# Attention stage: values projection and its PSUM evacuation moved later in the step, from the scalar engine to the vector engine, with PE and vector orders rearranged around it

A Trainium2 kernel in raw Bass, reviewed for correctness before it was run.

## The reference

~~~python
import numpy as np
import jax
import jax.numpy as jnp
def _softmax(x, axis=-1):
    return jax.nn.softmax(x, axis=axis)
def _gelu(x):
    return jax.nn.gelu(x, approximate=True)
def _silu(x):
    return jax.nn.silu(x)
def _sigmoid(x):
    return jax.nn.sigmoid(x)
def _layernorm(x, axis=-1, eps=1e-05):
    m = jnp.mean(x, axis=axis, keepdims=True)
    v = jnp.var(x, axis=axis, keepdims=True)
    return (x - m) / jnp.sqrt(v + eps)
def _scatter_add(tgt, idx, src, axis=0):
    return tgt.at[idx].add(src)
def _segment_sum(src, seg, n):
    return jax.ops.segment_sum(src, seg, n)
kernel_name = 'mk_early_fusion_d1_tok_img768_r4_749f57'
def setup_inputs(seed: int=0):
    np.random.seed(seed)
    _w = jnp.asarray
    def _rec_inputs():
        import jax
        import jax.numpy as jnp
        _rk = jax.random.key(seed)
        x = 7.57192e-06 + 1.00007 * jax.random.normal(jax.random.fold_in(_rk, 1), (64, 3, 224, 224), jnp.float32)
        txt = 1.59752e-10 + 0.999997 * jax.random.normal(jax.random.fold_in(_rk, 2), (64, 32, 192), jnp.float32)
        return (x, txt)
    x, txt = _rec_inputs()
    def _L0_tok_setup():
        import jax, jax.numpy as jnp
        import numpy as np
        IMG, P, C, E = (224, 16, 3, 192)
        OFFSETS = [(0, 4), (4, 0), (0, -4), (-4, 0)]
        NSHIFT = 1 + len(OFFSETS)
        D = P * P * C * NSHIFT
        LN_EPS = 1e-05
        def _shifted(x, dx, dy):
            y = jnp.roll(x, shift=(dx, dy), axis=(2, 3))
            if dx > 0:
                y = y.at[:, :, :dx, :].set(0.0)
            elif dx < 0:
                y = y.at[:, :, dx:, :].set(0.0)
            if dy > 0:
                y = y.at[:, :, :, :dy].set(0.0)
            elif dy < 0:
                y = y.at[:, :, :, dy:].set(0.0)
            return y
        key = jax.random.key(seed)
        k1, k2 = jax.random.split(key)
        x = jax.random.normal(k1, (64, C, IMG, IMG), dtype=jnp.float32)
        proj_w = jax.random.normal(k2, (E, D), dtype=jnp.float32) * 0.02
        proj_b = jnp.zeros((E,), dtype=jnp.float32)
        gamma = jnp.ones((E,), dtype=jnp.float32)
        beta = jnp.zeros((E,), dtype=jnp.float32)
        return {'x': x, 'proj_w': proj_w, 'proj_b': proj_b, 'gamma': gamma, 'beta': beta}
    _L0_tok_all = _L0_tok_setup()
    _L0_tok_in = {k: v for k, v in _L0_tok_all.items() if k in ('proj_w', 'proj_b', 'gamma', 'beta')}
    del _L0_tok_all
    def _L0_attn_setup():
        import jax, jax.numpy as jnp
        import numpy as np
        DIM = 192
        NUM_HEADS = 12
        HEAD_DIM = DIM // NUM_HEADS
        SCALE = HEAD_DIM ** (-0.5)
        B, N = (4, 512)
        key = jax.random.key(seed)
        k1, k2, k3, k4 = jax.random.split(key, 4)
        x = jax.random.normal(k1, (B, N, DIM), dtype=jnp.float32)
        Wq = jax.random.normal(k2, (DIM, DIM), dtype=jnp.float32) * DIM ** (-0.5)
        Wkv = jax.random.normal(k3, (2 * DIM, DIM), dtype=jnp.float32) * DIM ** (-0.5)
        Wproj = jax.random.normal(k4, (DIM, DIM), dtype=jnp.float32) * DIM ** (-0.5)
        return {'x': x, 'Wq': Wq, 'Wkv': Wkv, 'Wproj': Wproj}
    _L0_attn_all = _L0_attn_setup()
    _L0_attn_in = {k: v for k, v in _L0_attn_all.items() if k in ('Wq', 'Wkv', 'Wproj')}
    del _L0_attn_all
    def _L0_ffn_setup():
        import jax, jax.numpy as jnp
        import numpy as np
        B, S, H, D, E = (4, 512, 192, 256, 8)
        TOP_K = 2
        EPS = 1e-08
        LN_EPS = 1e-05
        def _gelu(t):
            return jax.nn.gelu(t, approximate=False)
        def _layer_norm(t, gamma, beta):
            mu = jnp.mean(t, axis=-1, keepdims=True)
            var = jnp.mean(jnp.square(t - mu), axis=-1, keepdims=True)
            return (t - mu) * jax.lax.rsqrt(var + LN_EPS) * gamma + beta
        key = jax.random.key(seed)
        ks = jax.random.split(key, 8)
        x = jax.random.normal(ks[0], (B, S, H), dtype=jnp.float32)
        w1 = jax.random.normal(ks[1], (H, H // 2), dtype=jnp.float32) * 0.02
        b1 = jnp.zeros((H // 2,), dtype=jnp.float32)
        w2 = jax.random.normal(ks[2], (H // 2, E), dtype=jnp.float32) * 0.02
        b2 = jnp.zeros((E,), dtype=jnp.float32)
        a_dn = float(np.sqrt(6.0 / (H + D)))
        a_up = float(np.sqrt(6.0 / (D + H)))
        down_w = jax.random.uniform(ks[3], (E, H, D), dtype=jnp.float32, minval=-a_dn, maxval=a_dn)
        down_b = jnp.zeros((E, D), dtype=jnp.float32)
        up_w = jax.random.uniform(ks[4], (E, D, H), dtype=jnp.float32, minval=-a_up, maxval=a_up)
        gamma = jnp.ones((H,), dtype=jnp.float32)
        beta = jnp.zeros((H,), dtype=jnp.float32)
        return {'x': x, 'w1': w1, 'b1': b1, 'w2': w2, 'b2': b2, 'down_w': down_w, 'down_b': down_b, 'up_w': up_w, 'gamma': gamma, 'beta': beta}
    _L0_ffn_all = _L0_ffn_setup()
    _L0_ffn_in = {k: v for k, v in _L0_ffn_all.items() if k in ('w1', 'b1', 'w2', 'b2', 'down_w', 'down_b', 'up_w', 'gamma', 'beta')}
    del _L0_ffn_all
    return {'x': x, 'txt': txt, 'L0_tok_proj_w': _L0_tok_in['proj_w'], 'L0_tok_proj_b': _L0_tok_in['proj_b'], 'L0_tok_gamma': _L0_tok_in['gamma'], 'L0_tok_beta': _L0_tok_in['beta'], 'L0_attn_Wq': _L0_attn_in['Wq'], 'L0_attn_Wkv': _L0_attn_in['Wkv'], 'L0_attn_Wproj': _L0_attn_in['Wproj'], 'L0_ffn_w1': _L0_ffn_in['w1'], 'L0_ffn_b1': _L0_ffn_in['b1'], 'L0_ffn_w2': _L0_ffn_in['w2'], 'L0_ffn_b2': _L0_ffn_in['b2'], 'L0_ffn_down_w': _L0_ffn_in['down_w'], 'L0_ffn_down_b': _L0_ffn_in['down_b'], 'L0_ffn_up_w': _L0_ffn_in['up_w'], 'L0_ffn_gamma': _L0_ffn_in['gamma'], 'L0_ffn_beta': _L0_ffn_in['beta']}
def reference(x, txt, L0_tok_proj_w, L0_tok_proj_b, L0_tok_gamma, L0_tok_beta, L0_attn_Wq, L0_attn_Wkv, L0_attn_Wproj, L0_ffn_w1, L0_ffn_b1, L0_ffn_w2, L0_ffn_b2, L0_ffn_down_w, L0_ffn_down_b, L0_ffn_up_w, L0_ffn_gamma, L0_ffn_beta):
    import jax
    import jax.numpy as jnp
    def _L0_tok_ref(x, proj_w, proj_b, gamma, beta):
        import jax, jax.numpy as jnp
        import numpy as np
        IMG, P, C, E = (224, 16, 3, 192)
        OFFSETS = [(0, 4), (4, 0), (0, -4), (-4, 0)]
        NSHIFT = 1 + len(OFFSETS)
        D = P * P * C * NSHIFT
        LN_EPS = 1e-05
        def _shifted(x, dx, dy):
            y = jnp.roll(x, shift=(dx, dy), axis=(2, 3))
            if dx > 0:
                y = y.at[:, :, :dx, :].set(0.0)
            elif dx < 0:
                y = y.at[:, :, dx:, :].set(0.0)
            if dy > 0:
                y = y.at[:, :, :, :dy].set(0.0)
            elif dy < 0:
                y = y.at[:, :, :, dy:].set(0.0)
            return y
        B = x.shape[0]
        gh = IMG // P
        stacked = jnp.concatenate([x] + [_shifted(x, dx, dy) for dx, dy in OFFSETS], axis=1)
        patches = stacked.reshape(B, C * NSHIFT, gh, P, gh, P)
        patches = patches.transpose(0, 2, 4, 3, 5, 1)
        patches = patches.reshape(B, gh * gh, D)
        h = jnp.einsum('bnd,ed->bne', patches, proj_w) + proj_b
        mu = jnp.mean(h, axis=-1, keepdims=True)
        var = jnp.var(h, axis=-1, keepdims=True)
        out = (h - mu) * jax.lax.rsqrt(var + LN_EPS) * gamma + beta
        return out
    def _L0_attn_ref(x, Wq, Wkv, Wproj):
        import jax, jax.numpy as jnp
        import numpy as np
        DIM = 192
        NUM_HEADS = 12
        HEAD_DIM = DIM // NUM_HEADS
        SCALE = HEAD_DIM ** (-0.5)
        B, N = (4, 512)
        b, n, c = x.shape
        h, d = (NUM_HEADS, HEAD_DIM)
        q = (x @ Wq.T).reshape(b, n, h, d)
        kv = (x @ Wkv.T).reshape(b, n, h, 2 * d)
        k, v = (kv[..., :d], kv[..., d:])
        attn = jnp.einsum('bnhd,bmhd->bhnm', q, k) * SCALE
        neg_inf = jnp.finfo(attn.dtype).min
        attn = attn.at[..., 1:, 0].set(neg_inf)
        attn = jax.nn.softmax(attn, axis=-1)
        out = jnp.einsum('bhnm,bmhd->bnhd', attn, v).reshape(b, n, c)
        out = out @ Wproj.T
        return out
    def _L0_ffn_ref(x, w1, b1, w2, b2, down_w, down_b, up_w, gamma, beta):
        import jax, jax.numpy as jnp
        import numpy as np
        B, S, H, D, E = (4, 512, 192, 256, 8)
        TOP_K = 2
        EPS = 1e-08
        LN_EPS = 1e-05
        def _gelu(t):
            return jax.nn.gelu(t, approximate=False)
        def _layer_norm(t, gamma, beta):
            mu = jnp.mean(t, axis=-1, keepdims=True)
            var = jnp.mean(jnp.square(t - mu), axis=-1, keepdims=True)
            return (t - mu) * jax.lax.rsqrt(var + LN_EPS) * gamma + beta
        logits = _gelu(x @ w1 + b1) @ w2 + b2
        routing = jax.nn.softmax(logits, axis=-1)
        topv, topi = jax.lax.top_k(routing, TOP_K)
        sparse = jnp.sum(jax.nn.one_hot(topi, E, dtype=routing.dtype) * topv[..., None], axis=-2)
        sparse = sparse / (jnp.sum(sparse, axis=-1, keepdims=True) + EPS)
        z = _gelu(jnp.einsum('bsh,ehd->bsed', x, down_w) + down_b)
        expert_out = jnp.einsum('bsed,edh->bseh', z, up_w)
        moe_out = jnp.einsum('bseh,bse->bsh', expert_out, sparse)
        return _layer_norm(x + moe_out, gamma, beta)
    h = _L0_tok_ref(x, L0_tok_proj_w, L0_tok_proj_b, L0_tok_gamma, L0_tok_beta)
    h = jnp.concatenate([h, txt], axis=1)
    h = h + _L0_attn_ref(_layernorm(h, axis=-1), L0_attn_Wq, L0_attn_Wkv, L0_attn_Wproj)
    h = h + _L0_ffn_ref(_layernorm(h, axis=-1), L0_ffn_w1, L0_ffn_b1, L0_ffn_w2, L0_ffn_b2, L0_ffn_down_w, L0_ffn_down_b, L0_ffn_up_w, L0_ffn_gamma, L0_ffn_beta)
    return h
_drawn_inputs = setup_inputs
def setup_inputs(seed=0):
    import zlib
    import numpy as np
    out = dict(_drawn_inputs(seed))
    spreads = {'L0_tok_proj_b': (0.0, 0.1),
     'L0_tok_gamma': (1.0, 0.2),
     'L0_tok_beta': (0.0, 0.1),
     'L0_ffn_b1': (0.0, 0.1),
     'L0_ffn_b2': (0.0, 0.1),
     'L0_ffn_down_b': (0.0, 0.355),
     'L0_ffn_gamma': (1.0, 0.2),
     'L0_ffn_beta': (0.0, 0.1)}
    factors = {}
    for name, (base, spread) in spreads.items():
        noise = np.random.default_rng([zlib.crc32(name.encode()), seed]).standard_normal(out[name].shape)
        drawn = base * np.exp(spread * noise) if base else spread * noise
        out[name] = jnp.asarray(drawn.astype(out[name].dtype))
    for name, factor in factors.items():
        out[name] = (out[name] * factor).astype(out[name].dtype)
    return out
~~~

## The kernel before

This version passed the check below.

Parts that the change does not touch are left out, as marked.

~~~python
from contextlib import ExitStack
import concourse.bass as bass
from concourse import mybir
ALU = mybir.AluOpType
ACT = mybir.ActivationFunctionType
AX = mybir.AxisListType
F32 = mybir.dt.float32
F32R = mybir.dt.float32r
P = 128
E = 192
EW = 256
HEADS, HD = 12, 16
PAIRS = HEADS // 2
GRID = 14
NP = GRID * GRID
TXT = 32
PT, TT = NP // 2, TXT // 2
TOK = PT + TT
N = 2 * TOK
KC, KH = 6, 6
LN_EPS = 1e-5
GATE_EPS = 1e-8
SCALE = HD ** -0.5
MASKED = -(2.0 ** 100)
EXPERTS, DFF = 8, 256
MT = EXPERTS * DFF // P
W1N = E // 2
def at_least(eng, sem, count):
    if not isinstance(count, int) or count > 0:
        eng.wait_ge(sem, count)
class Image:
    def __init__(self, jj, k, B):
        self.n = 4 * jj + k
        self.half = 2 * jj + k // 2
        self.par, self.quad = k % 2, k % 4
        self.live = not isinstance(self.n, int) or 0 <= self.n < B
def run_steps(eng, B, step):
    def peeled(i):
        step(lambda d: Image(0, i + d, B))
    for i in range(4):
        peeled(i)
    with eng.Fori(1, B // 4 - 1) as jj:
        for q in range(4):
            step(lambda d: Image(jj, q + d, B))
    for i in range(B - 4, B + 2):
        peeled(i)
def stage_attention(nc, B, x_k, txt, w_center, w_halo, tok_b, tok_g, tok_beta, wqk, wv, wproj,
                    ident_d, aug_d, h1_d):
    with ExitStack() as ctx:
        def sb(name, shape, dt=F32):
            return ctx.enter_context(nc.sbuf_tensor(name, shape, dt))
        def psum(name, shape):
            return ctx.enter_context(nc.psum_tensor(name, shape, F32))
        def sem(name):
            return ctx.enter_context(nc.semaphore(name))
# ... lines 56 to 75 left out
        xn = [sb(f"xn{b}", [TOK, 2, EW]) for b in range(2)]
        v = [sb(f"v{b}", [TOK, 2, HEADS, 32]) for b in range(2)]
        q_aug = [sb(f"q_aug{b}", [P, PAIRS, N], F32R) for b in range(2)]
        k_aug = [[sb(f"k_aug{b}{e}", [P, PAIRS, N], F32R) for e in range(2)] for b in range(2)]
# ... lines 80 to 89 left out
        maxes = sb("maxes", [TOK, 2, 2, PAIRS])
        neg_max = sb("neg_max", [HEADS, N], F32R)
        o_t = sb("o_t", [P, 3, N])
        o_n = sb("o_n", [TOK, 2, EW])
        r_sum = sb("r_sum", [TOK, 2, HEADS, 1])
        h1 = sb("h1", [TOK, 2, E])
        ps_s = psum("ps_s", [P, 4, 512])
        ps_tok = psum("ps_tok", [P, 512])
        ps_t = psum("ps_t", [P, 512])
        ps_a = psum("ps_a", [P, 512])
        ps_b = psum("ps_b", [P, 512])
        names = """w_load const_ready w_split w_sum
            x_shift tok_done tok_biased stats1 rstd1 centred h_ready stats2 rstd2 xn_once xn_ready
            xn_turned xh_ready xl_ready qk_done qh_ready ql_ready qk_low v_done v_ready
            aug_stored max_scores max_read max_turned max_ready exp_scores exp_done
            av_done ot_ready o_tokens recip o_once o_ready o_turned oh_ready ol_ready proj_done h1_ready sums chain zeroed
# ... lines 106 to 112 left out
        X_DMAS, Q_DMAS = 5, 8
# ... lines 114 to 117 left out
        def _(sp):
# ... lines 119 to 140 left out
            def load_image(im):
                i, b = im.n, im.par
                at_least(sp, s["tok_done"], i - 1)
                src = x_k[i]
# ... lines 145 to 152 left out
            def load_text(im):
                at_least(sp, s["h1_ready"], im.n - 3)
                sp.dma_start(h[im.quad][PT:TOK, :, :], txt[im.n].rearrange("(t p) e -> p t e", p=TT)
                             ).then_inc(txt_in[im.par], 16)
            def store_qk(im):
                i, b = im.n, im.par
                sp.wait_ge(s["qh_ready"], 2 * i + 2)
                sp.wait_ge(s["ql_ready"], 2 * i + 2)
# ... lines 161 to 163 left out
            def load_qk(im):
                b = im.par
                sp.wait_ge(s["aug_stored"], 64 * (im.n + 1))
                for e in range(2):
# ... lines 168 to 172 left out
            def place_max(im):
                b = im.par
                sp.wait_ge(s["max_ready"], im.n + 1)
                for e in range(2):
# ... lines 177 to 188 left out
            sp.wait_ge(s["zeroed"], 1)
            load_image(Image(0, 0, B))
            load_text(Image(0, 0, B))
            load_image(Image(0, 1, B))
            def step(at):
                if at(2).live:
# ... lines 195 to 207 left out
        W_TOTAL = (1 + 1 + 4 + 1 + 3 + 9 + 8 + 8) * 16
# ... lines 209 to 222 left out
                pool.wait_ge(s["ln_chain"], 2 * i + 1)
                nc.gpsimd.tensor_tensor(rstd[0:PT, 0:2], var_eps[0:PT, 0:2], neg_half[0:PT, :], ALU.pow
                                        ).then_inc(s["rstd1"], 1)
            def root2(i):
                pool.wait_ge(s["stats2"], i + 1)
                nc.gpsimd.tensor_tensor(var_eps[:, 2:4], mv[:, 2:4, 1], eps[0:TOK, 0:2], ALU.add
                                        ).then_inc(s["ln_chain"], 1)
                pool.wait_ge(s["ln_chain"], 2 * i + 2)
                nc.gpsimd.tensor_tensor(rstd[:, 2:4], var_eps[:, 2:4], neg_half[0:TOK, :], ALU.pow
                                        ).then_inc(s["rstd2"], 1)
            def tokens(i, j, b):
                root1(i)
                root2(i)
            pool.wait_ge(s["zeroed"], 1)
            tokens(0, 0, 0)
            tokens(1, 0, 1)
            with pool.Fori(1, B // 2) as j:
                for b in range(2):
                    tokens(2 * j + b, j, b)
        @block.scalar
        def _(act):
            def high(dst, src, sem_name):
                nc.scalar.copy(dst, src).then_inc(s[sem_name], 1)
            def shift(im):
                i, b = im.n, im.par
                act.wait_ge(x_in[b], 16 * X_DMAS * (im.half + 1))
                at_least(act, s["tok_done"], i - 1)
                g = GRID
                nc.scalar.copy(xk[b][:, 6, :, 0:g - 1], xk[b][:, 0, :, 1:g])
                nc.scalar.copy(xk[b][0:64, 7, :, 0:g - 1], xk[b][0:64, 1, :, 1:g])
                nc.scalar.copy(xk[b][64:P, 7, :, 1:g], xk[b][64:P, 4, :, 0:g - 1])
                nc.scalar.copy(xk[b][:, 8, :, 1:g], xk[b][:, 5, :, 0:g - 1]).then_inc(s["x_shift"], 1)
            def inputs(im):
                i = im.n
                act.wait_ge(s["xn_turned"], i + 1)
                at_least(act, s["v_done"], i)
                high(x_h[:], ps_t[:, 0:2 * N].rearrange("p (a n) -> p a n", a=2), "xh_ready")
                at_least(act, s["aug_stored"], 64 * i)
                act.wait_ge(s["qk_done"], 2 * i + 1)
                high(qk_c[:, 0:2, 0, :], ps_a[0:96, 0:2 * N].rearrange("p (a n) -> p a n", a=2), "qh_ready")
                act.wait_ge(s["qk_done"], 2 * i + 2)
                high(qk_c[:, 2:4, 1, :], ps_b[0:96, 0:2 * N].rearrange("p (a n) -> p a n", a=2), "qh_ready")
                act.wait_ge(s["v_done"], i + 1)
                nc.scalar.copy(v[im.par][:, :, :, 0:HD],
                               ps_t[0:TOK, 0:2 * E].rearrange("p (t h d) -> p t h d", t=2, h=HEADS)
                               ).then_inc(s["v_ready"], 1)
            def weights(im, before):
                i = im.n
                act.wait_ge(s["max_turned"], i + 1)
                if before.live:
                    act.wait_ge(max_in[before.par], 32 * (before.half + 1))
                nc.scalar.activation(neg_max[:], ps_b[0:HEADS, 0:N], ACT.Copy, scale=-1.0).then_inc(s["max_ready"], 1)
                for g in range(6):
                    act.wait_ge(s["exp_scores"], 6 * i + g + 1)
                    t, pp = g % 2, 2 * (g // 2)
                    nc.scalar.activation(probs[:, t, pp:pp + 2], scores(g % 2), ACT.Exp, scale=SCALE
                                         ).then_inc(s["exp_done"], 1)
                act.wait_ge(s["av_done"], i + 1)
                at_least(act, s["o_tokens"], i)
                nc.scalar.copy(o_t[:, 0:2], ps_a[:, 0:2 * N].rearrange("p (a n) -> p a n", a=2))
                nc.scalar.copy(o_t[:, 2], ps_b[:, 0:N]).then_inc(s["ot_ready"], 1)
            def outputs(im):
                i = im.n
                act.wait_ge(s["o_turned"], i + 1)
                at_least(act, s["proj_done"], i)
                high(o_h[:], ps_t[:, 0:2 * N].rearrange("p (a n) -> p a n", a=2), "oh_ready")
            shift(Image(0, 0, B))
            shift(Image(0, 1, B))
            act.wait_ge(s["w_load"], W_TOTAL)
            high(wqk_h[:], wqk_f[:], "w_split")
            high(wv_h[:], wv_f[:], "w_split")
            high(wp_h[:], wp_f[:], "w_split")
            def step(at):
                if at(0).live:
                    inputs(at(0))
                if at(-2).live:
                    outputs(at(-2))
                if at(2).live:
                    shift(at(2))
                if at(-1).live:
                    weights(at(-1), at(-2))
            run_steps(act, B, step)
        @block.tensor
        def _(pe):
            def contract(out, lhs, rhs):
                for n, (a, c) in enumerate(zip(lhs, rhs)):
                    mm = pe.matmul(out, a, c, start=(n == 0), stop=(n == len(lhs) - 1))
                return mm
# ... lines 311 to 314 left out
            def project_patches(im, start, stop):
                i, b = im.n, im.par
                if start == 0:
                    pe.wait_ge(x_in[b], 16 * X_DMAS * (im.half + 1))
# ... lines 319 to 334 left out
            def turn_tokens(im):
                pe.wait_ge(s["xn_ready"], im.n + 1)
                at_least(pe, s["v_ready"], im.n)
                turn(xn[im.par], ps_t).then_inc(s["xn_turned"], 1)
            def queries_keys(i, half):
                if half == 0:
# ... lines 341 to 348 left out
                mm.then_inc(s["qk_done"], 1)
            def values(i):
                for t in range(2):
                    mm = contract(ps_t[0:TOK, t * E:(t + 1) * E],
                                  act_parts(x_h, x_l, slice(t * TOK, (t + 1) * TOK)),
                                  w_parts(wv_h, wv_l, slice(0, E)))
                mm.then_inc(s["v_done"], 1)
            def max_scores(im, groups):
                i, b = im.n, im.par
                for g in groups:
                    t, pp = g // 3, 2 * (g % 3)
                    if g == 0:
                        pe.wait_ge(q_in[b], 16 * Q_DMAS * (im.half + 1))
                    if g < 2:
                        at_least(pe, s["exp_done"], 6 * (i - 1) + g + 5)
                    else:
                        pe.wait_ge(s["max_read"], 6 * i + g - 1)
                    for a in range(2):
                        for e in range(2):
                            mm = pe.matmul(ps_s[0:TOK, 2 * (g % 2) + a, e * N:(e + 1) * N],
                                           q_aug[b][:, pp + a, t * TOK:(t + 1) * TOK],
                                           k_aug[b][e][:, pp + a, :], start=True, stop=True)
                    mm.then_inc(s["max_scores"], 1)
            def turn_max(i):
                pe.wait_ge(s["max_read"], 6 * i + 6)
                for t in range(2):
                    mm = pe.transpose(ps_b[0:HEADS, t * TOK:(t + 1) * TOK],
                                      maxes[:, t].rearrange("p e a -> p (e a)"), ident[0:TOK, 0:TOK])
                mm.then_inc(s["max_turned"], 1)
            def key_scores(i, b, g):
                t, pp = g % 2, 2 * (g // 2)
                if g >= 2:
                    pe.wait_ge(s["exp_done"], 6 * i + g - 1)
                for a in range(2):
                    for e in range(2):
                        mm = pe.matmul(ps_s[0:TOK, 2 * (g % 2) + a, e * N:(e + 1) * N],
                                       k_aug[b][e][:, pp + a, t * TOK:(t + 1) * TOK],
                                       q_aug[b][:, pp + a, :], start=True, stop=True)
                mm.then_inc(s["exp_scores"], 1)
            def attend(i, b, n):
                pe.wait_ge(s["exp_done"], 6 * i + 2 * n + 2)
                if n == 0:
                    pe.wait_ge(s["v_ready"], i + 1)
                    at_least(pe, s["h1_ready"], i)
                if n == 2:
                    pe.wait_ge(s["max_ready"], i + 1)
                dst = (ps_a[:, 0:N], ps_a[:, N:2 * N], ps_b[:, 0:N])[n]
                for k in range(2):
                    for q in range(4):
                        mm = pe.matmul(dst[32 * q:32 * q + 32], v[b][:, k, 4 * n + q, :],
                                       probs[:, k, 2 * n + q // 2, q % 2, :],
                                       start=(k == 0), stop=(k == 1))
                if n == 2:
                    mm.then_inc(s["av_done"], 1)
            def output_tokens(i):
                pe.wait_ge(s["ot_ready"], i + 1)
                for t in range(2):
                    for n in range(3):
                        mm = pe.transpose((ps_a, ps_b)[t][0:TOK, n * P:(n + 1) * P],
                                          o_t[:, n, t * TOK:(t + 1) * TOK], ident[:, :])
                mm.then_inc(s["o_tokens"], 1)
            def turn_output(i, values_read):
                pe.wait_ge(s["o_ready"], i + 1)
                pe.wait_ge(s["v_ready"], values_read)
                turn(o_n, ps_t).then_inc(s["o_turned"], 1)
            def project_output(i):
                pe.wait_ge(s["oh_ready"], i + 1)
                pe.wait_ge(s["ol_ready"], i + 1)
                for t in range(2):
                    mm = contract(ps_a[0:TOK, t * E:(t + 1) * E],
                                  act_parts(o_h, o_l, slice(t * TOK, (t + 1) * TOK)),
                                  w_parts(wp_h, wp_l, slice(0, E)))
                mm.then_inc(s["proj_done"], 1)
            def step(at):
                new, scored, done, ahead = at(0), at(-1), at(-2), at(1)
                def patches(start, stop):
                    if ahead.live:
                        project_patches(ahead, start, stop)
                def maxima(*groups):
                    if scored.live:
                        max_scores(scored, groups)
                if new.live:
                    turn_tokens(new)
                maxima(2)
                if done.live:
                    output_tokens(done.n)
                patches(0, 8)
                if new.live:
                    queries_keys(new.n, 0)
                maxima(3)
                if new.live:
                    queries_keys(new.n, 1)
                maxima(4)
                if new.live:
                    values(new.n)
                maxima(5)
                if done.live:
                    turn_output(done.n, new.n + 1 if new.live else B)
                patches(8, 14)
                if new.live and (done.live or scored.live):
                    pe.wait_ge(s["ql_ready"], 2 * new.n + 2)
                if done.live:
                    project_output(done.n)
                if scored.live:
                    turn_max(scored.n)
                patches(14, 24)
                if scored.live:
                    i, b = scored.n, scored.par
                    pe.wait_ge(max_in[b], 32 * (scored.half + 1))
                    for g in range(4):
                        key_scores(i, b, g)
                    attend(i, b, 0)
                    key_scores(i, b, 4)
                    key_scores(i, b, 5)
                    attend(i, b, 1)
                if new.live:
                    max_scores(new, (0, 1))
                if scored.live:
                    attend(i, b, 2)
            pe.wait_ge(s["sums"], 4)
            project_patches(Image(0, 0, B), 0, 24)
            pe.wait_ge(s["w_split"], 6)
            run_steps(pe, B, step)
        @block.vector
        def _(dve):
            for b in range(2):
                nc.vector.memset(xk[b][:, KC:KC + KH].rearrange("p t a c -> p (t a c)"), 0.0)
                for e in range(2):
                    nc.vector.memset(k_aug[b][e][:].rearrange("p a n -> p (a n)").bitcast(F32), 0.0
                                     ).then_inc(s["const_ready"], 1)
                nc.vector.memset(q_aug[b][:].rearrange("p a n -> p (a n)").bitcast(F32), 0.0)
                nc.vector.memset(v[b][:].rearrange("p t h d -> p (t h d)"), 1.0)
            nc.vector.memset(low_half[0:64, :], 0.0)
            nc.vector.memset(low_half[64:P, :], -1.0)
            nc.vector.memset(eps[:], LN_EPS)
            nc.vector.memset(neg_half[:], -0.5).then_inc(s["zeroed"], 1)
            dve.wait_ge(s["w_load"], W_TOTAL)
            for n in range(4):
                at_least(dve, s["sums"], n)
                nc.vector.tensor_tensor(w_tok[:, 0:KC, :], w_tok[:, 0:KC, :], w_add[:, n], ALU.add
                                        ).then_inc(s["sums"], 1)
            dve.wait_ge(s["w_split"], 3)
            for f, hi, lo in ((wqk_f, wqk_h, wqk_l), (wv_f, wv_h, wv_l), (wp_f, wp_h, wp_l)):
                nc.vector.tensor_tensor(lo[:], f[:], hi[:].bitcast(F32), ALU.subtract).then_inc(s["w_split"], 1)
            def moments(src, rows, k):
                for t in range(2):
                    nc.vector.bn_stats(stats[0:rows, k + t, :], src[0:rows, t, :]).then_inc(s["chain"], 1)
            def tokens(im):
                i, q = im.n, im.quad
                dve.wait_ge(s["tok_done"], i + 1)
                nc.vector.tensor_tensor(h_pre[0:PT], ps_tok[0:PT, 0:2 * E].rearrange("p (t e) -> p t e", t=2),
                                        tokb[0:PT].unsqueeze(1).broadcast_to([PT, 2, E]), ALU.add
                                        ).then_inc(s["tok_biased"], 1)
                dve.wait_ge(s["tok_biased"], i + 1)
                moments(h_pre, PT, 0)
                dve.wait_ge(s["chain"], 4 * i + 2)
                nc.vector.memset(wait_pad[:, 0:1], 0.0)
                for t in range(2):
                    ins = nc.vector.bn_aggr(mv[0:PT, t, :], stats[0:PT, t, :])
                ins.then_inc(s["stats1"], 1)
                dve.wait_ge(s["stats1"], i + 1)
                for t in range(2):
                    ins = nc.vector.scalar_tensor_tensor(h_gam[0:PT, t, :], h_pre[0:PT, t, :], mv[0:PT, t, 0:1],
                                                         tokg[0:PT, :], ALU.subtract, ALU.mult)
                ins.then_inc(s["centred"], 1)
                dve.wait_ge(s["centred"], i + 1)
                dve.wait_ge(s["rstd1"], i + 1)
                for t in range(2):
                    ins = nc.vector.scalar_tensor_tensor(h[q][0:PT, t, :], h_gam[0:PT, t, :], rstd[0:PT, t:t + 1],
                                                         tokbeta[0:PT, :], ALU.mult, ALU.add)
                ins.then_inc(s["h_ready"], 1)
            def norm2(im):
                i, b, q = im.n, im.par, im.quad
                dve.wait_ge(s["h_ready"], i + 1)
                dve.wait_ge(txt_in[b], 16 * (im.half + 1))
                moments(h[q], TOK, 2)
                dve.wait_ge(s["chain"], 4 * i + 4)
                nc.vector.memset(wait_pad[:, 0:1], 0.0)
                for t in range(2):
                    ins = nc.vector.bn_aggr(mv[:, 2 + t, :], stats[:, 2 + t, :])
                ins.then_inc(s["stats2"], 1)
                dve.wait_ge(s["rstd2"], i + 1)
                at_least(dve, s["xn_turned"], i - 1)
                for t in range(2):
                    ins = nc.vector.tensor_scalar(xn[b][:, t, 0:E], h[q][:, t, :], mv[:, 2 + t, 0:1],
                                                  rstd[:, 2 + t:3 + t], ALU.subtract, ALU.mult)
                ins.then_inc(s["xn_once"], 1)
                dve.wait_ge(s["xn_once"], i + 1)
                nc.vector.tensor_copy(xn[b][:, :, E:EW], xn[b][:, :, P:E]).then_inc(s["xn_ready"], 1)
            def low_parts(src, hi, lo, sem_name):
                nc.vector.tensor_tensor(lo[:, 0, :], src[:, 0:N], hi[:, 0, :].bitcast(F32), ALU.subtract)
                nc.vector.scalar_tensor_tensor(lo[:, 1, :], hi[:, 1, :].bitcast(F32), low_half[:, 0:1],
                                               src[:, N:2 * N], ALU.mult, ALU.add).then_inc(s[sem_name], 1)
            def low_tokens(i):
                dve.wait_ge(s["xh_ready"], i + 1)
                at_least(dve, s["v_done"], i)
                low_parts(ps_t, x_h, x_l, "xl_ready")
            def low_qk(i, m):
                ps, slot = ((ps_a, 1), (ps_b, 0))[m]
                dve.wait_ge(s["qh_ready"], 2 * i + 1 + m)
                nc.vector.tensor_tensor(qk_c[:, 2 * m:2 * m + 2, slot, :],
                                        ps[0:96, 0:2 * N].rearrange("p (a n) -> p a n", a=2),
                                        qk_c[:, 2 * m:2 * m + 2, 1 - slot, :].bitcast(F32),
                                        ALU.subtract).then_inc(s["ql_ready"], 1)
            def read_max(i, g):
                dve.wait_ge(s["max_scores"], 6 * i + g + 1)
                if g == 0:
                    at_least(dve, s["max_turned"], i)
                t, pp = g // 3, 2 * (g % 3)
                nc.vector.tensor_reduce(maxes[:, t, :, pp:pp + 2].rearrange("p e a -> p a e"),
                                        scores(g % 2), AX.X, ALU.max).then_inc(s["max_read"], 1)
            def normalise(i):
                dve.wait_ge(s["o_tokens"], i + 1)
                o = [ps[0:TOK, 0:HEADS * 32].rearrange("p (h d) -> p h d", d=32) for ps in (ps_a, ps_b)]
                for t in range(2):
                    ins = nc.vector.reciprocal(r_sum[:, t], o[t][:, :, HD:HD + 1])
                ins.then_inc(s["recip"], 1)
                dve.wait_ge(s["recip"], i + 1)
                at_least(dve, s["o_turned"], i)
                for t in range(2):
                    ins = nc.vector.tensor_tensor(o_n[:, t, 0:E].rearrange("p (h d) -> p h d", h=HEADS),
                                                  o[t][:, :, 0:HD], r_sum[:, t].broadcast_to([TOK, HEADS, HD]),
                                                  ALU.mult)
                ins.then_inc(s["o_once"], 1)
                dve.wait_ge(s["o_once"], i + 1)
                nc.vector.tensor_copy(o_n[:, :, E:EW], o_n[:, :, P:E]).then_inc(s["o_ready"], 1)
            def low_o(i):
                dve.wait_ge(s["oh_ready"], i + 1)
                at_least(dve, s["proj_done"], i)
                low_parts(ps_t, o_h, o_l, "ol_ready")
            def residual(im):
                i = im.n
                dve.wait_ge(s["proj_done"], i + 1)
                at_least(dve, h1_out, 16 * i)
                nc.vector.tensor_tensor(h1[:], ps_a[0:TOK, 0:2 * E].rearrange("p (t e) -> p t e", t=2),
                                        h[im.quad][:], ALU.add).then_inc(s["h1_ready"], 1)
            def step(at):
                new, scored, done, ahead = at(0), at(-1), at(-2), at(1)
                def maximum(g):
                    if scored.live:
                        read_max(scored.n, g)
                maximum(0)
                if new.live:
                    low_tokens(new.n)
                maximum(1)
                if done.live:
                    normalise(done.n)
                maximum(2)
                if new.live:
                    low_qk(new.n, 0)
                maximum(3)
                if new.live:
                    low_qk(new.n, 1)
                maximum(4)
                if done.live:
                    low_o(done.n)
                maximum(5)
                if done.live:
                    residual(done)
                if ahead.live:
                    tokens(ahead)
                    norm2(ahead)
            tokens(Image(0, 0, B))
            norm2(Image(0, 0, B))
            run_steps(dve, B, step)
def stage_experts(nc, B, h1_d, w1, b1, w2, b2, down_w, down_b, up_w, gamma, beta, ident_d, out):
    PAIR = 4
    NN = PAIR * TOK
    steps = B // 2
    with ExitStack() as ctx:
        def sb(name, shape, dt=F32):
            return ctx.enter_context(nc.sbuf_tensor(name, shape, dt))
        def psum(name, shape):
            return ctx.enter_context(nc.psum_tensor(name, shape, F32))
        def sem(name):
            return ctx.enter_context(nc.semaphore(name))
        ident = sb("ident2", [P, P])
        low_half = sb("low_half2", [P, 1])
        neg_half = sb("neg_half2", [P, PAIR])
        eps = sb("eps2", [P, PAIR])
        wait_pad = sb("wait_pad2", [P, 1])
        rank = sb("rank", [P, PAIR, EXPERTS])
        wd_f = sb("wd_f", [P, 2, EXPERTS * DFF])
        wd_h, wd_l = sb("wd_h", [P, 2, EXPERTS * DFF], F32R), sb("wd_l", [P, 2, EXPERTS * DFF], F32R)
        w1_f = sb("w1_f", [P, 2, W1N])
        w1_h, w1_l = sb("w1_h", [P, 2, W1N], F32R), sb("w1_l", [P, 2, W1N], F32R)
        wu_f = sb("wu_f", [P, MT, E])
        wu_h, wu_l = sb("wu_h", [P, MT, E], F32R), sb("wu_l", [P, MT, E], F32R)
        w2s = sb("w2s", [W1N, EXPERTS])
        b1s = sb("b1s", [W1N, 1])
        b2s = sb("b2s", [P, EXPERTS])
        bd = sb("bd", [P, MT])
        gam = sb("gam", [P, E])
        bet = sb("bet", [P, E])
        hin = [sb(f"hin{b}", [TOK, PAIR, E]) for b in range(2)]
        hres = [sb(f"hres{b}", [TOK, PAIR, E]) for b in range(2)]
        x2 = [sb(f"x2{b}", [TOK, PAIR, EW]) for b in range(2)]
        x_h = [sb(f"fx_h{b}", [P, 2, NN], F32R) for b in range(2)]
        x_l = [sb(f"fx_l{b}", [P, 2, NN], F32R) for b in range(2)]
        gates = [sb(f"gates{b}", [TOK, PAIR, EXPERTS]) for b in range(2)]
        u = sb("u", [W1N, NN])
        z = [sb(f"z{b}", [P, 2, NN]) for b in range(2)]
        z_h = [sb(f"z_h{b}", [P, 2, NN], F32R) for b in range(2)]
        z_l = [sb(f"z_l{b}", [P, 2, NN], F32R) for b in range(2)]
        acc = [sb(f"acc{b}", [TOK, PAIR, E]) for b in range(2)]
        y = sb("y", [TOK, PAIR, E])
# ... lines 655 to 674 left out
        LOADS = 7 * 16
        ROUTE = 21
# ... lines 677 to 769 left out
        def _(act):
            act.wait_ge(s["w_load"], LOADS)
            nc.scalar.copy(w1_h[:], w1_f[:]).then_inc(s["w_split"], 1)
            def high_x(j, b):
                act.wait_ge(s["turned"], j + 1)
                at_least(act, s["down_done"], 16 * (j - 1))
                nc.scalar.copy(x_h[b][:], ps_x[:, :, 0:NN]).then_inc(s["xh_ready"], 1)
            def hidden_router(j):
                act.wait_ge(s["w1_done"], j + 1)
# ... lines 779 to 784 left out
            def hidden(j, e):
                at_least(act, s["up_done"], 8 * j + e - 1)
                for n in range(2):
# ... lines 788 to 791 left out
                    act.wait_ge(s["z_ready"], 16 * j + m + 1)
                    nc.scalar.copy(z_h[e % 2][:, n, :], z[e % 2][:, n, :]).then_inc(s["zh_ready"], 1)
            def step(j, b, last=False):
                for e in range(EXPERTS):
                    hidden(j, e)
                    if not last and e == 2:
                        high_x(j + 1, 1 - b)
                    if not last and e == 3:
                        hidden_router(j + 1)
                    if not last and e == 5:
                        exp_router(j + 1)
            high_x(0, 0)
            act.wait_ge(s["down_load"], 3 * 16)
            nc.scalar.copy(wd_h[:], wd_f[:]).then_inc(s["w_split"], 1)
            hidden_router(0)
            act.wait_ge(s["up_load"], 4 * 16)
            nc.scalar.copy(wu_h[:], wu_f[:]).then_inc(s["w_split"], 1)
            exp_router(0)
            step(0, 0)
# ... lines 811 to 817 left out
        def _(pe):
# ... lines 819 to 863 left out
            def step(j, b, first=False, last=False):
                if first:
                    pe.wait_ge(s["w_low"], 2)
                for e in range(EXPERTS):
# ... lines 868 to 870 left out
                    if e:
                        up(j, e - 1)
                    elif not first:
                        up(j - 1, EXPERTS - 1)
                    if not last and e == 2:
                        turn(j + 1, 1 - b)
                    if not last and e == 3:
                        router_hidden(j + 1, 1 - b)
                    if not last and e == 4:
                        logits(j + 1)
            pe.wait_ge(s["w_load"], LOADS)
# ... lines 882 to 894 left out
        def _(dve):
# ... lines 896 to 977 left out
            def gather(j, b, e, last=False):
                if e < EXPERTS - 1:
                    low_hidden(j, e + 1)
                elif not last:
                    low_hidden(j + 1, 0)
                dve.wait_ge(s["up_done"], 8 * j + e + 1)
                if e == 0:
                    dve.wait_ge(s["gates_ready"], j + 1)
                else:
                    dve.wait_ge(s["acc_done"], 8 * j + e)
                for t in range(PAIR):
                    base = x2[b] if e == 0 else acc[b]
                    ins = nc.vector.scalar_tensor_tensor(
                        acc[b][:, t, :], ps_u[0:TOK, 2 * (e % 2) + t // 2, (t % 2) * E:(t % 2 + 1) * E],
# ... lines 992 to 1000 left out
            def step(j, jj, b, first=False, last=False, norm=True):
                if not first:
                    result_moments(j - 1, 1 - b, 2 * j + 1 - (1 if last else 0))
                gather(j, b, 0)
                if not first:
                    result_scale(j - 1, 1 - b)
                gather(j, b, 1)
                if not last:
                    low_x(j + 1, 1 - b)
                gather(j, b, 2)
                if norm:
                    norm_moments(jj + 1, b, 2 if first else 2 * j + 2)
                gather(j, b, 3)
                if not last:
                    logits_in(j + 1)
                if norm:
                    norm_scale(j + 2, b)
                gather(j, b, 4)
                gather(j, b, 5)
                if not last:
                    route_largest(j + 1)
                gather(j, b, 6)
                if not last:
                    route_gates(j + 1, 1 - b)
                gather(j, b, 7, last=last)
# ... lines 1026 to 1049 left out
def early_fusion(nc, x_k, txt, w_center, w_halo, tok_b, tok_g, tok_beta, wqk, wv, wproj,
                 w1, b1, w2, b2, down_w, down_b, up_w, gamma, beta, ident, out):
    B = x_k.shape[0]
    aug_d = nc.dram_tensor("aug_d", (2, 4, 34, PAIRS, N), F32, kind="Internal").ap()
    h1_d = nc.dram_tensor("h1_d", (B, TOK, 2, E), F32, kind="Internal").ap()
    stage_attention(nc, B, x_k, txt, w_center, w_halo, tok_b, tok_g, tok_beta, wqk, wv, wproj, ident, aug_d, h1_d)
    stage_experts(nc, B, h1_d, w1, b1, w2, b2, down_w, down_b, up_w, gamma, beta, ident, out)
def kernel(**inputs):
# ... lines 1058 to 1061 left out
    B = a["x"].shape[0]
# ... lines 1063 to 1072 left out
    halo = np.concatenate([right[576:768], left[0:192],
                           w5[2][:, :, 0:4].reshape(192, E), w5[4][:, :, 12:16].reshape(192, E)])
    wq = a["attn_Wq"].reshape(PAIRS, 2, HD, E).transpose(1, 2, 0, 3)
    wkv = a["attn_Wkv"].reshape(HEADS, 2, HD, E)
    wk = wkv[:, 0].reshape(PAIRS, 2, HD, E).transpose(1, 2, 0, 3)
    wqk = np.concatenate([wq.reshape(E, E), wk.reshape(E, E)]).T
    wide = lambda v: np.broadcast_to(v, (P, v.shape[-1]))
# ... lines 1080 to 1090 left out
    for name, value in named.items():
        arrays[f"in_{name}"] = np.ascontiguousarray(value)
        args.append(nc.dram_tensor(f"in_{name}", value.shape, F32, kind="ExternalInput").ap())
    args.append(nc.dram_tensor("out", (B, N, E), F32, kind="ExternalOutput").ap())
# ... lines 1095 to 1097 left out
~~~

## The change

The change takes the copy of the value projection out of `ps_t` off the scalar engine, so that engine can go from the query/key copies straight to the attention output and the exponentials. On the PE, `turn_output` now uses `ps_t` before `values`, and `values` fills the gap after the first two `key_scores` groups, where the PE would otherwise wait for the exponentials. The query/key matmuls move one maximum group later to give their inputs more time. The vector engine's second normalisation is split in two, and the value copy sits in the gap while Pool computes the reciprocal root.

~~~diff
--- before.py
+++ after.py
@@ -261,12 +261,8 @@
                 act.wait_ge(s["qk_done"], 2 * i + 1)
                 high(qk_c[:, 0:2, 0, :], ps_a[0:96, 0:2 * N].rearrange("p (a n) -> p a n", a=2), "qh_ready")
                 act.wait_ge(s["qk_done"], 2 * i + 2)
                 high(qk_c[:, 2:4, 1, :], ps_b[0:96, 0:2 * N].rearrange("p (a n) -> p a n", a=2), "qh_ready")
-                act.wait_ge(s["v_done"], i + 1)
-                nc.scalar.copy(v[im.par][:, :, :, 0:HD],
-                               ps_t[0:TOK, 0:2 * E].rearrange("p (t h d) -> p t h d", t=2, h=HEADS)
-                               ).then_inc(s["v_ready"], 1)
             def weights(im, before):
                 i = im.n
                 act.wait_ge(s["max_turned"], i + 1)
                 if before.live:
@@ -406,11 +402,10 @@
                     for n in range(3):
                         mm = pe.transpose((ps_a, ps_b)[t][0:TOK, n * P:(n + 1) * P],
                                           o_t[:, n, t * TOK:(t + 1) * TOK], ident[:, :])
                 mm.then_inc(s["o_tokens"], 1)
-            def turn_output(i, values_read):
+            def turn_output(i):
                 pe.wait_ge(s["o_ready"], i + 1)
-                pe.wait_ge(s["v_ready"], values_read)
                 turn(o_n, ps_t).then_inc(s["o_turned"], 1)
             def project_output(i):
                 pe.wait_ge(s["oh_ready"], i + 1)
                 pe.wait_ge(s["ol_ready"], i + 1)
@@ -432,19 +427,19 @@
                 maxima(2)
                 if done.live:
                     output_tokens(done.n)
                 patches(0, 8)
+                maxima(3)
                 if new.live:
                     queries_keys(new.n, 0)
-                maxima(3)
+                maxima(4)
                 if new.live:
                     queries_keys(new.n, 1)
-                maxima(4)
-                if new.live:
-                    values(new.n)
+                if done.live:
+                    if not new.live:
+                        pe.wait_ge(s["v_ready"], B)
+                    turn_output(done.n)
                 maxima(5)
-                if done.live:
-                    turn_output(done.n, new.n + 1 if new.live else B)
                 patches(8, 14)
                 if new.live and (done.live or scored.live):
                     pe.wait_ge(s["ql_ready"], 2 * new.n + 2)
                 if done.live:
@@ -454,10 +449,15 @@
                 patches(14, 24)
                 if scored.live:
                     i, b = scored.n, scored.par
                     pe.wait_ge(max_in[b], 32 * (scored.half + 1))
-                    for g in range(4):
-                        key_scores(i, b, g)
+                    key_scores(i, b, 0)
+                    key_scores(i, b, 1)
+                if new.live:
+                    values(new.n)
+                if scored.live:
+                    key_scores(i, b, 2)
+                    key_scores(i, b, 3)
                     attend(i, b, 0)
                     key_scores(i, b, 4)
                     key_scores(i, b, 5)
                     attend(i, b, 1)
@@ -516,9 +516,9 @@
                 for t in range(2):
                     ins = nc.vector.scalar_tensor_tensor(h[q][0:PT, t, :], h_gam[0:PT, t, :], rstd[0:PT, t:t + 1],
                                                          tokbeta[0:PT, :], ALU.mult, ALU.add)
                 ins.then_inc(s["h_ready"], 1)
-            def norm2(im):
+            def norm2_moments(im):
                 i, b, q = im.n, im.par, im.quad
                 dve.wait_ge(s["h_ready"], i + 1)
                 dve.wait_ge(txt_in[b], 16 * (im.half + 1))
                 moments(h[q], TOK, 2)
@@ -526,8 +526,15 @@
                 nc.vector.memset(wait_pad[:, 0:1], 0.0)
                 for t in range(2):
                     ins = nc.vector.bn_aggr(mv[:, 2 + t, :], stats[:, 2 + t, :])
                 ins.then_inc(s["stats2"], 1)
+            def read_values(im):
+                dve.wait_ge(s["v_done"], im.n + 1)
+                nc.vector.tensor_copy(v[im.par][:, :, :, 0:HD],
+                                      ps_t[0:TOK, 0:2 * E].rearrange("p (t h d) -> p t h d", t=2, h=HEADS)
+                                      ).then_inc(s["v_ready"], 1)
+            def norm2_scale(im):
+                i, b, q = im.n, im.par, im.quad
                 dve.wait_ge(s["rstd2"], i + 1)
                 at_least(dve, s["xn_turned"], i - 1)
                 for t in range(2):
                     ins = nc.vector.tensor_scalar(xn[b][:, t, 0:E], h[q][:, t, :], mv[:, 2 + t, 0:1],
@@ -593,24 +600,29 @@
                 maximum(1)
                 if done.live:
                     normalise(done.n)
                 maximum(2)
+                maximum(3)
                 if new.live:
                     low_qk(new.n, 0)
-                maximum(3)
+                maximum(4)
                 if new.live:
                     low_qk(new.n, 1)
-                maximum(4)
                 if done.live:
                     low_o(done.n)
                 maximum(5)
                 if done.live:
                     residual(done)
                 if ahead.live:
                     tokens(ahead)
-                    norm2(ahead)
+                    norm2_moments(ahead)
+                if new.live:
+                    read_values(new)
+                if ahead.live:
+                    norm2_scale(ahead)
             tokens(Image(0, 0, B))
-            norm2(Image(0, 0, B))
+            norm2_moments(Image(0, 0, B))
+            norm2_scale(Image(0, 0, B))
             run_steps(dve, B, step)
 def stage_experts(nc, B, h1_d, w1, b1, w2, b2, down_w, down_b, up_w, gamma, beta, ident_d, out):
     PAIR = 4
     NN = PAIR * TOK
~~~

## The check

The check is the build for the chip, then a run in the instruction-level simulator with its race detector on. The run must end, and the outputs must be finite and agree with the reference within bounds. The ways it can end:

A. it passes
B. a data race: two accesses to the same memory (SBUF, PSUM or DRAM) that nothing orders, a PSUM bank conflict among them
C. a semaphore race: a wait that different increments can meet, or an increment or clear that is not ordered with a wait and can change what the wait sees
D. deadlock or hang: instructions wait on each other for ever, whether the build finds the cycle, the simulator stops, or the run times out
E. NaN or inf turns up in an output or on the way
F. wrong values: finite, but they differ from the reference by more than the check allows
G. a read of memory that was never written or still holds another tile's data, or an access out of bounds
H. the build refuses the kernel: no space, an operand or instruction that the hardware rules do not allow, or a check of the builder such as low-precision accumulation
I. the chip stops the program with an error

## The review, before the run

**`ps_t`, the bank whose order of use changed.** Within step i the bank now holds the turned `xn`, then the turned `o_n` of image i-2, then the values of image i.
- `xn` to `o_n`: the ACT and DVE readers finish with `xh_ready` and `xl_ready`. `queries_keys(new.n, 0)` multiplies both `x_h` and `x_l`, so it must wait for both, and it still precedes `turn_output`. Its wait lines are not shown.
- `o_n` to values: `project_output` waits for `oh_ready` and `ol_ready` and precedes `values`. In steps 0 and 1 there is no `done`, and `values` follows `queries_keys` directly.
- Values to the next `xn`: `turn_tokens` has `at_least(pe, s["v_ready"], im.n)`. At step i+1 that count is i+1, exactly image i's copy.
- Step B has no `turn_tokens`, so that wait is missing before `turn_output(B-2)`. `pe.wait_ge(s["v_ready"], B)` closes this.
- ACT and DVE never read the bank together. `low_tokens` and `low_o` wait for ACT's copy, and `read_values` waits for `v_done`.

**`v[par]`.** DVE writes image i after `v_done >= i+1`. `attend(i-2)`, the last reader of that parity, ran on the PE in step i-1, before `values(i)`. `attend(i)` waits for `v_ready >= i+1`. The ones in columns 16 to 31 come from an early memset, now on the same engine as the copy and long before it.

**`x_h`, `x_l`.** They live longer because `values` is later. Both overwriters still wait for `v_done >= i`.

**Counts.** `v_done` and `v_ready` each rise once per image, from PE and DVE alone, up to B. `read_values` runs for every live `new`, including B-1, where `ahead` is dead. `chain` keeps its four increments per image in the same order.

**Cycles between PE and DVE.**
- Group 3 needs `max_read` 6i+2, group 4 needs 6i+3 and group 5 needs 6i+4 (i here the scored image). The DVE order is max 2, max 3, `low_qk` 0, max 4, `low_qk` 1, `low_o`, max 5. The PE order is group 3, qk 0, group 4, qk 1, `turn_output`, group 5. Every wait points to earlier work.
- `low_o` needs `turn_output`, which needs `o_ready` from `normalise`, before max 2 on DVE.
- `read_values` waits for `values(i)`, which sits behind `max_in`. That chain is `turn_max`, ACT's `max_ready`, then SP's `place_max`. `turn_max` needs max 5 and `project_output` needs `low_o`; both precede `read_values` on DVE.
- `tokens(ahead)` needs `tok_done`, finished by `patches(14, 24)` before `values`. `attend(i-1, b, 0)` needs `h1_ready`, and `residual` is earlier on DVE.
- `norm2_scale(ahead)` feeds only the next step's `turn_tokens`.
- ACT now waits on less in `inputs`, which adds no edge.

**Split normalisation.** `mv` and `rstd` are still ordered by `stats2`, Pool and `dve.wait_ge(s["rstd2"], i + 1)`. No later `norm2_moments` overtakes a `norm2_scale`.

**`ps_a`, `ps_b`, `ps_s`.** `ql_ready >= 2i+2` still guards `project_output` and `turn_max`. `turn_max` waits for all six maxima before `key_scores` reuses `ps_s`. The query/key matmuls come later than before, so their ordering after earlier work is no weaker.

**Operands and numerics.** The copy keeps the shapes ACT used: 114 partitions, 2 by 12 by 16, fp32 from PSUM to fp32 SBUF. The Trainium skill's PSUM page allows VectorE to read PSUM. Neither `norm2` nor the two-argument `turn_output` has a caller left in the code shown.

**Least trusted place.** The hidden waits of `queries_keys` now carry the whole protection of `ps_t` before `turn_output`. Its operands force those waits to exist, and the earlier passing version needed them too.

Chances: A 0.92, B 0.025, C 0.01, D 0.02, E 0.003, F 0.01, G 0.004, H 0.007, I 0.001.

Forecast: A

## The result

The version passed the check.

## Which parts matter

Each of these was run through the same check:

- the change without its part at lines 265 to 268 (from `act.wait_ge(s["v_done"], i + 1)`) of the kernel before: failed with a data race ("PsumBankConflict: PSUM bank conflict (core 0): DVE READ(ps_t) and the earlier Activation READ(ps_t) both use PSUM bank 5, partitions 0-31, and nothing orders them: the earlier instruction is Activation instruction #15 and engine DVE is only synchronized with Activation instructions through #14. Two engines may not access one 2048-byte PSUM bank within the same 32-partition quadrant at the same time, reads included and whether or not their bytes overlap (here partitions 0-113 on Activation and 0-113 on DVE): the bank is one single-ported RAM per partition")

## Why

The version passed. The riskiest area is `ps_t`, because the change alters both who reads it and the order in which its three contents take turns.

**ACT and DVE on the bank.** In the new code `read_values` waits only for the PE: `dve.wait_ge(s["v_done"], im.n + 1)`. That is enough only because ACT's copy of the values is gone.

The run that kept ACT's lines failed with `PsumBankConflict`, a read against a read. `ps_s` fills four banks and `ps_tok` one, so bank 5 is `ps_t`.

The number can be counted out if ACT's copies are numbered from 1. Two calls of `shift` give 8, the weight splits give 3, and `inputs` of image 0 gives 3 more. The values copy of image 0 is then #15, and the second `qh_ready` copy is #14. DVE was synchronised only through #14, which `low_qk` waits for.

**A further fault in that variant (by reading; the run did not report it).** On ACT, the `v_done` wait in `inputs(1)` stands before `weights(0)`, which raises `max_ready`. On the PE, the wait for `max_in` of image 0 stands before `values(1)`, and SP's `place_max` waits for `max_ready`. ACT would wait for `values(1)` while the PE waits for `max_in`. The bank conflict was reported first.

**From the turned `xn` to `turn_output`.** `turn_output` waits for `o_ready`. `normalise` raises it after `low_tokens` in the same DVE step, and `low_tokens` has waited for `xh_ready`. So both readers of the turned `xn` are behind that wait. The waits hidden in `queries_keys`, whose lines are not shown, should guard the same boundary.

**From the turned `o_n` to values.** `project_output` waits for `oh_ready` and `ol_ready` and precedes `values` on the PE. In step 1 nothing is `done`, but `ql_ready` is waited for, and DVE raises it after `low_tokens`. In step 0 no line shown protects it; the left-out waits of `queries_keys`, whose matmuls need `x_h` and `x_l`, must do so.

**From values to the next content.** `at_least(pe, s["v_ready"], im.n)` in `turn_tokens` covers every step with a `new` image. Step B has none, so `pe.wait_ge(s["v_ready"], B)` stands before `turn_output`. Leaving that line out would remove the direct wait on the last copy; `o_ready` would still come after that copy, since `normalise(B-2)` follows `read_values(B-1)` on DVE (by reading, not run).

**The wait removed from `turn_output`.** Before, the call passed `new.n + 1`. On the PE `turn_output` now stands before `values(new.n)`. Had the old count stayed, the PE would wait there for a `v_ready` that depends on its own later `values` (not run).

**`v` and the counts.** `values(i)` follows `attend(i-2)` in PE order, so `v_done` also covers the last reader of that parity. `attend(i)` waits for `v_ready` at i+1. One increment per image comes from `read_values`, which is guarded by `new.live` and so also runs for B-1.

**DVE order.** `residual` and `tokens(ahead)` come before `read_values`. They need `project_output` and `patches(14, 24)`, both before `values` on the PE. `norm2_scale` comes after, and only the next step's `turn_tokens` needs its result.

**Not settled.** One part was left out in a run. That run shows the removal on ACT is necessary; the other orderings rest on reading the code. Nothing shown measures whether the move saves time.

## On a chip

In the code shown, the accesses to `ps_t` are ordered by semaphore increments attached to the engine instructions together with program order on one engine, so they do not depend on the simulator's timing; the Trainium skill's page on PSUM says that two engines on one bank and quadrant at the same time, reads included, raise an error on the chip. Whether the new order shortens a step on a chip, and how close the outputs come there, nothing shown tells.

## The review in hindsight

The forecast was right. The deciding step was to list the contents of `ps_t` in order and to name a wait at each boundary, including step B, where `turn_tokens` is absent.

One statement is too strong: "The hidden waits of `queries_keys` now carry the whole protection of `ps_t` before `turn_output`." The shown line `pe.wait_ge(s["o_ready"], i + 1)` protects it too, since on DVE `low_tokens(new.n)` precedes `normalise(done.n)`, and `low_tokens` waits for `xh_ready`.

As far as the code shown tells, the hidden waits are the sole guard only before `values` in step 0. For steps 0 and 1 the review says that `values` "follows `queries_keys` directly". Patch matmuls lie between, and in step 1 so do the `ql_ready` wait, `turn_max` and two `key_scores` groups. The conclusion stands.

The review says "ACT and DVE never read the bank together" without naming the deletion of ACT's copy as what makes this true. The run without that deletion shows it is.

## What to carry to other kernels

When a PSUM copy moves from one engine to another, check that the old copy is gone and that the new reader is ordered with every other engine that reads or writes the bank; two reads with nothing between them failed in the run here. When several results take turns in one bank and their order changes, list the turns afresh and find a wait for each boundary, also in the first and last trips where some turns are missing. A wait that moves ahead of the work that satisfies it on the same engine has to go or change its count, and another guard must then be found for what it protected (by reading, not run).
